# Bank assignment and hand-over for the first chunk's gate inputs, from input projection into the recurrent loop

A Trainium2 kernel in raw Bass, reviewed for correctness before it was run.

## The reference

~~~python
import numpy as np
import jax
import jax.numpy as jnp
def _softmax(x, axis=-1):
    return jax.nn.softmax(x, axis=axis)
def _gelu(x):
    return jax.nn.gelu(x, approximate=True)
def _silu(x):
    return jax.nn.silu(x)
def _sigmoid(x):
    return jax.nn.sigmoid(x)
def _layernorm(x, axis=-1, eps=1e-05):
    m = jnp.mean(x, axis=axis, keepdims=True)
    v = jnp.var(x, axis=axis, keepdims=True)
    return (x - m) / jnp.sqrt(v + eps)
def _scatter_add(tgt, idx, src, axis=0):
    return tgt.at[idx].add(src)
def _segment_sum(src, seg, n):
    return jax.ops.segment_sum(src, seg, n)
kernel_name = 'mk_cond_resid_d4_seqx_r4_45e015'
def setup_inputs(seed: int=0):
    np.random.seed(seed)
    _w = jnp.asarray
    def _rec_inputs():
        import jax
        import jax.numpy as jnp
        _rk = jax.random.key(seed)
        x = -0.000125 + 0.9999 * jax.random.normal(jax.random.fold_in(_rk, 1), (2, 1024, 256), jnp.float32)
        _lenS = 1024 - jax.random.randint(jax.random.fold_in(_rk, 7), (2,), 0, max(1, 1024 // 4) + 1, jnp.int32)
        _lenS2 = 1024 - jax.random.randint(jax.random.fold_in(_rk, 8), (2,), 0, max(1, 1024 // 4) + 1, jnp.int32)
        cond_1024 = 0.00782532 + 1.00527 * jax.random.normal(jax.random.fold_in(_rk, 11), (2, 256), jnp.float32)
        return (x, cond_1024)
    x, cond_1024 = _rec_inputs()
    def _L0_cond_setup():
        import jax, jax.numpy as jnp
        import numpy as np
        B, S, D = (8, 1024, 256)
        H = 16
        HD = D // H
        ACT_DIM = 256
        key = jax.random.key(seed)
        ks = jax.random.split(key, 10)
        s = 0.02
        return {'hidden_states': jax.random.normal(ks[0], (B, S, D), jnp.float32), 'activation': jax.random.normal(ks[1], (B, ACT_DIM), jnp.float32), 'W_q': jax.random.normal(ks[2], (D, D), jnp.float32) * s, 'b_q': jnp.zeros((D,), jnp.float32), 'W_kv': jax.random.normal(ks[3], (ACT_DIM, 2 * D), jnp.float32) * s, 'b_kv': jnp.zeros((2 * D,), jnp.float32), 'no_op_k': jax.random.normal(ks[4], (1, H, 1, HD), jnp.float32) * s, 'no_op_v': jax.random.normal(ks[5], (1, H, 1, HD), jnp.float32) * s, 'W_proj': jax.random.normal(ks[6], (D, D), jnp.float32) * s, 'b_proj': jnp.zeros((D,), jnp.float32)}
    _L0_cond_all = _L0_cond_setup()
    _L0_cond_in = {k: v for k, v in _L0_cond_all.items() if k in ('W_q', 'b_q', 'W_kv', 'b_kv', 'no_op_k', 'no_op_v', 'W_proj', 'b_proj')}
    del _L0_cond_all
    def _L1_cond_setup():
        import jax, jax.numpy as jnp
        import numpy as np
        TOP_K = 2
        N_EXPERTS = 8
        N_SHARED = 1
        EPS = 1e-09
        key = jax.random.key(seed)
        ks = jax.random.split(key, 10)
        B, T, d = (2, 512, 256)
        h_s, h_r, E = (512, 128, N_EXPERTS)
        return {'x': jax.random.normal(ks[0], (B, T, d), jnp.float32), 't_emb': jax.random.normal(ks[1], (B, d), jnp.float32), 'router_w': jax.random.normal(ks[2], (E, d), jnp.float32) * 0.01, 'router_t_w': jax.random.normal(ks[3], (E, d), jnp.float32) * 0.01, 'router_bias': jnp.zeros((E,), jnp.float32), 'sw1': jax.random.normal(ks[4], (h_s, d), jnp.float32) * 0.02, 'sw3': jax.random.normal(ks[5], (h_s, d), jnp.float32) * 0.02, 'sw2': jax.random.normal(ks[6], (d, h_s), jnp.float32) * 0.02, 'rw1': jax.random.normal(ks[7], (E, h_r, d), jnp.float32) * 0.02, 'rw2': jax.random.normal(ks[8], (E, d, h_r), jnp.float32) * 0.02}
    _L1_cond_all = _L1_cond_setup()
    _L1_cond_in = {k: v for k, v in _L1_cond_all.items() if k in ('router_w', 'router_t_w', 'router_bias', 'sw1', 'sw3', 'sw2', 'rw1', 'rw2')}
    del _L1_cond_all
    def _L2_cond_setup():
        import jax, jax.numpy as jnp
        import numpy as np
        B, N, D, C = (32, 64, 256, 256)
        key = jax.random.key(seed)
        k1, k2, k3, k4 = jax.random.split(key, 4)
        scale = 1.0 / np.sqrt(D)
        return {'encoded_utterance': jax.random.normal(k1, (B, D), dtype=jnp.float32), 'element_embeddings': jax.random.normal(k2, (B, N, D), dtype=jnp.float32), 'weight_matrix': jax.random.normal(k3, (2 * D, C), dtype=jnp.float32) * scale, 'W_proj': jax.random.normal(k4, (D, D), dtype=jnp.float32) * scale, 'b_proj': jnp.zeros((D,), dtype=jnp.float32)}
    _L2_cond_all = _L2_cond_setup()
    _L2_cond_in = {k: v for k, v in _L2_cond_all.items() if k in ('weight_matrix', 'W_proj', 'b_proj')}
    del _L2_cond_all
    def _L3_cond_setup():
        import jax, jax.numpy as jnp
        import numpy as np
        import math
        D = 256
        H = 256
        key = jax.random.key(seed)
        k1, k2, k3, k4 = jax.random.split(key, 4)
        x = jax.random.normal(k1, (64, 128, D), dtype=jnp.float32)
        h0 = jax.random.normal(k2, (64, H), dtype=jnp.float32)
        Wx = jax.random.normal(k3, (D, 4 * H), dtype=jnp.float32) / math.sqrt(D)
        Wh = jax.random.normal(k4, (H, 4 * H), dtype=jnp.float32) / math.sqrt(H)
        b = jnp.zeros((4 * H,), dtype=jnp.float32)
        return {'x': x, 'h0': h0, 'Wx': Wx, 'Wh': Wh, 'b': b}
    _L3_cond_all = _L3_cond_setup()
    _L3_cond_in = {k: v for k, v in _L3_cond_all.items() if k in ('Wx', 'Wh', 'b')}
    del _L3_cond_all
    return {'x': x, 'cond_1024': cond_1024, 'L0_cond_W_q': _L0_cond_in['W_q'], 'L0_cond_b_q': _L0_cond_in['b_q'], 'L0_cond_W_kv': _L0_cond_in['W_kv'], 'L0_cond_b_kv': _L0_cond_in['b_kv'], 'L0_cond_no_op_k': _L0_cond_in['no_op_k'], 'L0_cond_no_op_v': _L0_cond_in['no_op_v'], 'L0_cond_W_proj': _L0_cond_in['W_proj'], 'L0_cond_b_proj': _L0_cond_in['b_proj'], 'L1_cond_router_w': _L1_cond_in['router_w'], 'L1_cond_router_t_w': _L1_cond_in['router_t_w'], 'L1_cond_router_bias': _L1_cond_in['router_bias'], 'L1_cond_sw1': _L1_cond_in['sw1'], 'L1_cond_sw3': _L1_cond_in['sw3'], 'L1_cond_sw2': _L1_cond_in['sw2'], 'L1_cond_rw1': _L1_cond_in['rw1'], 'L1_cond_rw2': _L1_cond_in['rw2'], 'L2_cond_weight_matrix': _L2_cond_in['weight_matrix'], 'L2_cond_W_proj': _L2_cond_in['W_proj'], 'L2_cond_b_proj': _L2_cond_in['b_proj'], 'L3_cond_Wx': _L3_cond_in['Wx'], 'L3_cond_Wh': _L3_cond_in['Wh'], 'L3_cond_b': _L3_cond_in['b']}
def reference(x, cond_1024, L0_cond_W_q, L0_cond_b_q, L0_cond_W_kv, L0_cond_b_kv, L0_cond_no_op_k, L0_cond_no_op_v, L0_cond_W_proj, L0_cond_b_proj, L1_cond_router_w, L1_cond_router_t_w, L1_cond_router_bias, L1_cond_sw1, L1_cond_sw3, L1_cond_sw2, L1_cond_rw1, L1_cond_rw2, L2_cond_weight_matrix, L2_cond_W_proj, L2_cond_b_proj, L3_cond_Wx, L3_cond_Wh, L3_cond_b):
    import jax
    import jax.numpy as jnp
    def _L0_cond_ref(hidden_states, activation, W_q, b_q, W_kv, b_kv, no_op_k, no_op_v, W_proj, b_proj):
        import jax, jax.numpy as jnp
        import numpy as np
        B, S, D = (8, 1024, 256)
        H = 16
        HD = D // H
        ACT_DIM = 256
        b = hidden_states.shape[0]
        q = hidden_states @ W_q + b_q
        q = q.reshape(b, -1, H, HD).transpose(0, 2, 1, 3)
        kv = activation @ W_kv + b_kv
        k1, v1 = (kv[:, :D], kv[:, D:])
        k1 = k1.reshape(b, 1, H, HD).transpose(0, 2, 1, 3)
        v1 = v1.reshape(b, 1, H, HD).transpose(0, 2, 1, 3)
        k = jnp.concatenate([jnp.broadcast_to(no_op_k, (b, H, 1, HD)), k1], axis=2)
        v = jnp.concatenate([jnp.broadcast_to(no_op_v, (b, H, 1, HD)), v1], axis=2)
        scores = jnp.einsum('bhsd,bhkd->bhsk', q, k)
        w = jax.nn.softmax(scores, axis=-1)
        attn = jnp.einsum('bhsk,bhkd->bhsd', w, v)
        attn = attn.transpose(0, 2, 1, 3).reshape(b, -1, D)
        out = attn @ W_proj + b_proj
        return out
    def _L1_cond_ref(x, t_emb, router_w, router_t_w, router_bias, sw1, sw3, sw2, rw1, rw2):
        import jax, jax.numpy as jnp
        import numpy as np
        TOP_K = 2
        N_EXPERTS = 8
        N_SHARED = 1
        EPS = 1e-09
        B, T, C = x.shape
        N = B * T
        x_flat = x.reshape(N, C)
        shared_out = jnp.einsum('nh,dh->nd', jax.nn.silu(x_flat @ sw1.T) * (x_flat @ sw3.T), sw2)
        t_bias = t_emb @ router_t_w.T
        t_bias_flat = jnp.broadcast_to(t_bias[:, None, :], (B, T, N_EXPERTS)).reshape(N, N_EXPERTS)
        s = jax.nn.sigmoid((x_flat @ router_w.T + t_bias_flat).astype(jnp.float32))
        sel_scores = s + router_bias
        _, topk_idx = jax.lax.top_k(sel_scores, TOP_K)
        s_sel = jnp.take_along_axis(s, topk_idx, axis=1)
        denom = jnp.sum(s_sel, axis=1, keepdims=True)
        gates = jnp.where(denom > EPS, s_sel / (denom + EPS), 1.0 / TOP_K).astype(x.dtype)
        combine = jnp.sum(gates[:, :, None] * jax.nn.one_hot(topk_idx, N_EXPERTS, dtype=x.dtype), axis=1)
        H = jax.nn.gelu(jnp.einsum('nd,ehd->enh', x_flat, rw1), approximate=False)
        O = jnp.einsum('enh,edh->end', H, rw2)
        routed_out = jnp.einsum('end,ne->nd', O, combine)
        out = (shared_out + routed_out) / (N_SHARED + TOP_K)
        return out.reshape(B, T, C)
    def _L2_cond_ref(encoded_utterance, element_embeddings, weight_matrix, W_proj, b_proj):
        import jax, jax.numpy as jnp
        import numpy as np
        B, N, D, C = (32, 64, 256, 256)
        u = jax.nn.gelu(encoded_utterance @ W_proj + b_proj, approximate=False)
        W_u, W_e = (weight_matrix[:D], weight_matrix[D:])
        logits = (u @ W_u)[:, None, :] + jnp.einsum('bnd,dc->bnc', element_embeddings, W_e)
        return logits
    def _L3_cond_ref(x, h0, Wx, Wh, b):
        import jax, jax.numpy as jnp
        import numpy as np
        import math
        D = 256
        H = 256
        xz = jnp.einsum('ntd,dk->ntk', x, Wx) + b
        c0 = jnp.zeros_like(h0)
        def step(carry, xz_t):
            prev_h, prev_c = carry
            z = xz_t + prev_h @ Wh
            ai, af, ao, ag = jnp.split(z, 4, axis=1)
            i = jax.nn.sigmoid(ai)
            f = jax.nn.sigmoid(af)
            o = jax.nn.sigmoid(ao)
            g = jnp.tanh(ag)
            next_c = f * prev_c + i * g
            next_h = o * jnp.tanh(next_c)
            return ((next_h, next_c), next_h)
        _, hs = jax.lax.scan(step, (h0, c0), jnp.swapaxes(xz, 0, 1))
        return jnp.swapaxes(hs, 0, 1)
    x = x + _L0_cond_ref(x, cond_1024, L0_cond_W_q, L0_cond_b_q, L0_cond_W_kv, L0_cond_b_kv, L0_cond_no_op_k, L0_cond_no_op_v, L0_cond_W_proj, L0_cond_b_proj)
    x = x + _L1_cond_ref(x, cond_1024, L1_cond_router_w, L1_cond_router_t_w, L1_cond_router_bias, L1_cond_sw1, L1_cond_sw3, L1_cond_sw2, L1_cond_rw1, L1_cond_rw2)
    x = x + _L2_cond_ref(cond_1024, x, L2_cond_weight_matrix, L2_cond_W_proj, L2_cond_b_proj)
    x = x + _L3_cond_ref(x, cond_1024, L3_cond_Wx, L3_cond_Wh, L3_cond_b)
    return x
_drawn_inputs = setup_inputs
def setup_inputs(seed=0):
    import zlib
    import numpy as np
    out = dict(_drawn_inputs(seed))
    spreads = {'L0_cond_b_q': (0.0, 0.8),
     'L0_cond_b_kv': (0.0, 0.498),
     'L0_cond_b_proj': (0.0, 0.1),
     'L1_cond_router_bias': (0.0, 0.8),
     'L2_cond_b_proj': (0.0, 0.757),
     'L3_cond_b': (0.0, 2.0)}
    factors = {'L0_cond_W_q': 5.661,
     'L0_cond_no_op_k': 8.0,
     'L0_cond_no_op_v': 8.0,
     'L1_cond_router_w': 8.0,
     'L1_cond_router_t_w': 8.0,
     'L1_cond_sw1': 7.652,
     'L1_cond_sw3': 7.581,
     'L1_cond_sw2': 7.537,
     'L1_cond_rw1': 6.687,
     'L1_cond_rw2': 6.581,
     'L3_cond_Wh': 6.77}
    for name, (base, spread) in spreads.items():
        noise = np.random.default_rng([zlib.crc32(name.encode()), seed]).standard_normal(out[name].shape)
        drawn = base * np.exp(spread * noise) if base else spread * noise
        out[name] = jnp.asarray(drawn.astype(out[name].dtype))
    for name, factor in factors.items():
        out[name] = (out[name] * factor).astype(out[name].dtype)
    return out
~~~

## The kernel before

This version passed the check below.

Parts that the change does not touch are left out, as marked.

~~~python
from contextlib import ExitStack
import concourse.bass as bass
from concourse import mybir
F32 = mybir.dt.float32
ALU = mybir.AluOpType
ACT = mybir.ActivationFunctionType
AX = mybir.AxisListType
P = 128
B, T, D = 2, 1024, 256
C = D // P
HEADS = 16
HS = 512
MS = HS // P
E = 8
G4 = 4 * D
TOP_K = 2
EPS = 1e-9
CT = 256
CHUNKS = T // CT
NT = B * CT
Q = NT // P
HALVES = CT // P
XZ_COLS = 512
NXZ = Q * (G4 // XZ_COLS)
U_COLS = 64
Q_ORDER = tuple(range(0, Q, HALVES)) + tuple(q for q in range(Q) if q % HALVES)
XZ_BANKS = (7, 0, 1, 2, 3, 4)
LIN_BANKS = (4, 7)
U = 8
ITERS = T // U
HU = U // 2
J = 4
HC = D // J
GI, GF, GO, GC = 0, 1, 2, 3
CITERS = CT // U
STORES = 2
UPS = E + 2 * MS
UNITS = MS + E
OUTS = UNITS // 2
JOBS = UPS + C * OUTS
DOWN = 2 * UPS
SIDE_XZ = 2
assert HU == Q and C == 2 and JOBS + C + SIDE_XZ == CITERS
SMALL = {}
def _pack_small():
    at = 0
    for name, width in (("cond", C * B), ("b_q", C), ("b_kv", 2 * C), ("no_k", C), ("no_v", C),
                        ("b_proj", C), ("b_proj2", C), ("router", C * E), ("router_t", C * E),
                        ("router_bias", E), ("head", C * HEADS), ("before", E * E), ("ident", 16)):
        SMALL[name] = (at, at + width)
        at += width
    return at
N_SMALL = _pack_small()
def cond_stack_kernel(nc, x, small, wkv, wq, wproj, moe, wu, we, wproj2, wx, wh, bias_z, y):
    ctx = ExitStack()
    with ctx:
        def sb(name, shape):
            return ctx.enter_context(nc.sbuf_tensor(name, shape, F32))
        def sem(name):
            return ctx.enter_context(nc.semaphore(name))
        xz_dram = nc.dram_tensor("xz_scratch", (B, T, G4), F32).ap()
        comb_dram = nc.dram_tensor("comb_scratch", (CHUNKS, NT * E), F32).ap()
        small_sb = sb("small_sb", [P, N_SMALL])
        wkv_sb = sb("wkv_sb", [P, C, 2 * D])
        wq_sb = sb("wq_sb", [P, C, D])
        wproj_sb = sb("wproj_sb", [P, C, D])
        moe_sb = sb("moe_sb", [P, 2 * JOBS, P])
        wu_sb = sb("wu_sb", [P, C, D])
        we_sb = sb("we_sb", [P, C, D])
        wproj2_sb = sb("wproj2_sb", [P, C, D])
        wx_sb = sb("wx_sb", [P, C, G4])
        wh_sb = sb("wh_sb", [P, C, G4])
        bias_z_sb = sb("bias_z_sb", [P, G4])
        def part(name, pattern=None, **kw):
            ap = small_sb[:, SMALL[name][0]:SMALL[name][1]]
            return ap.rearrange(pattern, **kw) if pattern else ap
        cond = part("cond", "p (c b) -> p c b", c=C)
        b_q = part("b_q")
        b_kv = part("b_kv")
# ... lines 80 to 133 left out
        bank = [ctx.enter_context(nc.psum_tensor(f"bank{n}", [P, 512], F32)) for n in range(8)]
# ... lines 135 to 182 left out
        xz_made = sem("xz_made")
        xz_out = sem("xz_out")
        xz_stored = [sem(f"xz_stored{q}") for q in range(Q)]
        z_if = sem("z_if")
        z_c = sem("z_c")
        z_o = sem("z_o")
        t_if = sem("t_if")
        t_c = sem("t_c")
        t_o = sem("t_o")
        a_if = sem("a_if")
        a_c = sem("a_c")
        a_o = sem("a_o")
        kept = sem("kept")
# ... lines 196 to 213 left out
        def _(sp):
# ... lines 215 to 232 left out
            def gate_inputs(m):
                rows = [sp.snap(m * CT + half * P) for half in range(HALVES)]
                tiles = [sp.snap(m * NXZ + 2 * (at + 1)) for at in range(Q)]
                for at, q in enumerate(Q_ORDER):
                    b, half = q // HALVES, q % HALVES
                    sp.wait_ge(xz_out, tiles[at])
                    if half == 0:
                        for n in range(2):
# ... lines 241 to 253 left out
            def bring(used, n, block_):
                sp.wait_ge(block_used[n], used)
                sp.dma_start(blocks[:, n, :], moe_sb[:, bass.ds(block_, 1), :].rearrange("p a n -> p (a n)")
                             ).then_inc(block_in[n], 16)
            def rounds(i, first, length, job=None):
                with sp.Fori(0, length) as k:
                    at = [sp.snap(i * CT + k * U + (first * U + U + n * HU)) for n in range(2)]
                    used = sp.snap(i * CITERS + k + (first + 1))
                    if job is not None:
                        jobs = sp.snap(i * JOBS + k + (job + 1))
                        block_ = [sp.snap(k * 2 + (2 * job + n)) for n in range(2)]
                    for n in range(2):
                        stage(used, n, at[n])
                        if job is not None:
                            bring(jobs, n, block_[n])
            per_store = CITERS // STORES
            def store(i, piece):
                at, count = sp.snap(i * CT + piece * per_store * U), sp.snap(
                    i * CITERS + ((piece + 1) * per_store + 1))
                sp.wait_ge(added, count)
                sp.dma_start(y[:, :, :, bass.ds(at, per_store * U)],
                             stream[:, :, :, bass.ds(at, per_store * U)]).then_inc(y_stored, 16)
            keep_gates(0)
            sp.wait_ge(comb_stored, 32)
            spread(0)
            for m in range(1, CHUNKS):
                keep_gates(m)
            sp.wait_ge(w_in["up"], 16)
            for n in range(2):
                bring(1, n, n)
            sp.wait_ge(staged_clear, 1)
            gate_inputs(0)
            with sp.Fori(0, CHUNKS - 1) as i:
                chunk_, scaled = sp.snap(i + 1), sp.snap(i * E + E)
                gate_inputs_stored(i)
                sp.wait_ge(w_in["down"], 16)
                sp.wait_ge(comb_stored, 16 * (CHUNKS + 1))
                sp.wait_ge(expert_out, scaled)
                spread(chunk_)
                assert per_store == UPS
                rounds(i, 0, UPS, 1)
                store(i, 0)
                rounds(i, UPS, C * OUTS - 1, UPS + 1)
                rounds(i, JOBS - 1, C + SIDE_XZ)
                jobs = sp.snap(i * JOBS + (JOBS + 1))
                for n in range(2):
                    bring(jobs, n, n)
                store(i, 1)
                used = sp.snap(i * CITERS + CITERS)
                for n in range(2):
                    sp.wait_ge(staged_used[n], used)
                gate_inputs(i + 1)
            gate_inputs_stored(CHUNKS - 1)
            for piece in range(STORES):
                rounds(CHUNKS - 1, piece * per_store, per_store - piece)
                store(CHUNKS - 1, piece)
            sp.wait_ge(y_stored, 16 * STORES * CHUNKS)
        @block.gpsimd
        def _(pool):
            pool.sem_inc(x3_kept, 1)
            for q in range(Q):
                pool.sem_inc(xz_stored[q], 16)
            pool.sem_inc(added, 1)
            pool.sem_inc(comb_stored, 16)
            pool.sem_inc(x1_kept, 1)
            for n in range(2):
                pool.sem_inc(block_used[n], 1)
            pool.sem_inc(expert_taken, 1)
            pool.sem_inc(unit_taken, 1)
            pool.memset(staged[:, :, :, :], 0.0).then_inc(staged_clear, 1)
            with pool.Fori(0, CHUNKS) as i:
                pool.wait_ge(x1_out, i * C + C)
                pool.tensor_copy(stream[:, :, :, bass.ds(i * CT, CT)],
                                 x1[:, :, :].rearrange("p c (b t) -> p c b t", b=B)).then_inc(x1_kept, 1)
            def keep(m):
                pool.wait_ge(x3_out, m * (C * B) + C * B)
                pool.tensor_copy(stream[:, :, :, bass.ds(m * CT, CT)],
                                 x3[:, :, :].rearrange("p c (b t) -> p c b t", b=B)).then_inc(x3_kept, 1)
            def add(m, it):
                pool.wait_ge(x3_kept, m + 2)
                pool.wait_ge(hid, it * U + U + 1)
                out = stream[:, :, :, bass.ds(it * U, U)].rearrange("p c b t -> p (c b) t")
                pool.tensor_tensor(out, out, h_ring[:, :, :, :].rearrange("p u c b -> p (c b) u"),
                                   ALU.add).then_inc(added, 1)
            keep(0)
            with pool.Fori(0, CHUNKS - 1) as i:
                with pool.Fori(0, CITERS) as k:
                    add(i, i * CITERS + k)
                keep(i + 1)
            with pool.Fori(0, CITERS) as k:
                add(CHUNKS - 1, k + (CHUNKS - 1) * CITERS)
        @block.scalar
        def _(act):
            act.wait_ge(w_in["wq"], 16)
            for i in range(1, CHUNKS):
                times = slice(i * CT, (i + 1) * CT)
                act.dma_start(stream[:, :, :, times], x[:, :, :, times]).then_inc(x_in[i], 16)
            act.preload_act_table_set("sigmoid_and_others")
            act.wait_ge(small_in, 16)
            def weigh(i):
                act.wait_ge(d_made, i + 1)
                if i > 0:
                    act.wait_ge(attn_made, i * C)
                for b in range(B):
                    nc.scalar.activation(w1[:, b, :], bank[0][0:HEADS, b * CT:(b + 1) * CT], ACT.Sigmoid,
                                         bias=score_b[:, b:b + 1]).then_inc(w1_out, 1)
            def gate(i):
                act.wait_ge(s_in_out, i + 1)
                if i > 0:
                    act.wait_ge(comb_out, i)
                nc.scalar.activation(s_all[:, :, :].rearrange("p q e -> p (q e)"),
                                     s_in[:, :, :].rearrange("p q e -> p (q e)"), ACT.Sigmoid).then_inc(s_out, 1)
            def shared_gate(m):
                act.wait_ge(up_made, m + 1)
                if m >= 2:
                    act.wait_ge(gated_out, m - 1)
# ... lines 370 to 391 left out
            def steps(it, side=None):
                begun = [act.snap(it * U + u + 2) for u in range(U)]
                for u in range(U):
                    if side and u in side:
                        side[u]()
                    par, now = u % 2, begun[u]
                    act.wait_ge(t_if, now)
                    nc.scalar.activation(if_act[:, par, :, :, 0], t_if_b[:, 0:2, :, 0:B],
                                         ACT.Sigmoid).then_inc(a_if, 1)
                    act.wait_ge(t_c, now)
                    nc.scalar.activation(g_pairs[:, par, :, 1], t_c_b[:, :, 0:B], ACT.Tanh).then_inc(a_c, 1)
                    act.wait_ge(t_o, now)
                    nc.scalar.activation(o_act[:, par, :], t_if_b[:, 2, :, 0:B], ACT.Sigmoid).then_inc(a_o, 1)
                    act.wait_ge(cell, now)
                    nc.scalar.activation(c_tanh[:, par, :], cell_b[:, par, :, 1],
                                         ACT.Tanh).then_inc(cell_tanh, 1)
# ... lines 408 to 433 left out
        def _(dve):
# ... lines 435 to 474 left out
            def route(i):
                if i == 0:
# ... lines 477 to 479 left out
                    dve.wait_ge(term_out, 1)
                else:
                    dve.wait_ge(s_out, i)
                dve.wait_ge(route_made, i + 1)
# ... lines 484 to 497 left out
                step(nc.vector.tensor_tensor(sel[:, :, :], s_all[:, :, :],
                                             router_bias.unsqueeze(1).to_broadcast([P, Q, E]), ALU.add))
                nc.vector.tensor_tensor(beats[:, :, :, :], rivals, own, ALU.is_gt)
                step(nc.vector.tensor_tensor(ties[:, :, :, :], rivals, own, ALU.is_equal))
                step(nc.vector.tensor_tensor(ties[:, :, :, :], ties[:, :, :, :],
                                             before.unsqueeze(1).to_broadcast([P, Q, E, E]), ALU.mult))
                step(nc.vector.tensor_tensor(beats[:, :, :, :], beats[:, :, :, :], ties[:, :, :, :], ALU.add))
                step(nc.vector.tensor_reduce(rank[:, :, :], beats[:, :, :, :], AX.X, ALU.add))
                nc.vector.tensor_scalar(top[:, :, :], rank[:, :, :], float(TOP_K), None, ALU.is_lt)
                step(nc.vector.scalar_tensor_tensor(out=s_top[:, :, :], in0=rank[:, :, :], scalar=float(TOP_K),
                                                    in1=s_all[:, :, :], op0=ALU.is_lt, op1=ALU.mult))
                step(nc.vector.tensor_reduce(den[:, :], s_top[:, :, :], AX.X, ALU.add))
                nc.vector.tensor_scalar(den_ok[:, :], den[:, :], EPS, None, ALU.is_gt)
                step(nc.vector.tensor_scalar(den_eps[:, :], den[:, :], EPS, None, ALU.add))
                nc.vector.tensor_scalar(half_bad[:, :], den_ok[:, :], -1.0 / TOP_K, 1.0 / TOP_K, ALU.mult, ALU.add)
                step(nc.vector.reciprocal(den_inv[:, :], den_eps[:, :]))
                nc.vector.tensor_tensor(comb_b[:, :, :], top[:, :, :],
                                        half_bad[:, :].unsqueeze(2).to_broadcast([P, Q, E]), ALU.mult)
                step(nc.vector.tensor_tensor(inv_ok[:, :], den_inv[:, :], den_ok[:, :], ALU.mult))
                step(nc.vector.tensor_tensor(comb_a[:, :, :], s_top[:, :, :],
                                             inv_ok[:, :].unsqueeze(2).to_broadcast([P, Q, E]), ALU.mult))
                dve.wait_ge(comb_stored, i * 16 + 16)
                nc.vector.tensor_tensor(comb[:, :, :], comb_a[:, :, :], comb_b[:, :, :],
                                        ALU.add).then_inc(comb_out, 1)
                assert done[0] == steps
            def shared_units(m):
                pair = 4 + 2 * (m % 2)
                dve.wait_ge(sig_out, m + 1)
                nc.vector.tensor_tensor(gated[:, m % 2, :], sig[:, m % 2, :], bank[pair][:, :],
                                        ALU.mult).then_inc(gated_out, 1)
                dve.wait_ge(gated_out, m + 1)
                nc.vector.tensor_tensor(hidden[:, m, :], gated[:, m % 2, :], bank[pair + 1][:, :],
                                        ALU.mult).then_inc(shared_out, 1)
            def scale(e):
                nc.vector.tensor_tensor(hidden[:, MS + e, :], hidden[:, MS + e, :], comb_all[:, :, e],
                                        ALU.mult).then_inc(expert_out, 1)
            def layer2(m, c, src):
                nc.vector.scalar_tensor_tensor(out=x2[:, c, :].rearrange("p (b t) -> p b t", b=B),
                                               in0=src[:, :].rearrange("p (b t) -> p b t", b=B),
                                               scalar=1.0 / (1 + TOP_K),
                                               in1=stream[:, c, :, bass.ds(m * CT, CT)], op0=ALU.mult,
                                               op1=ALU.add).then_inc(x2_out, 1)
            def layer3(m, c, src):
                dve.wait_ge(x3_kept, m + 1)
                dve.wait_ge(lin_made, m * C + c + 1)
                for b in range(B):
                    cols = slice(b * CT, (b + 1) * CT)
                    nc.vector.scalar_tensor_tensor(out=x3[:, c, cols], in0=src[:, cols],
                                                   scalar=cond_out[:, c, b:b + 1], in1=x2[:, c, cols],
                                                   op0=ALU.add, op1=ALU.add).then_inc(x3_out, 1)
            def gate_inputs(m, first):
                for n in range(first, NXZ):
                    b = XZ_BANKS[n - first] if first else n % 4
                    q, g = Q_ORDER[n // 2], n % 2
                    cols = slice(g * XZ_COLS, (g + 1) * XZ_COLS)
                    if g == 0:
                        dve.wait_ge(xz_stored[q], m * 16 + 16)
                    dve.wait_ge(xz_made, m * NXZ + n + 1)
                    nc.vector.tensor_tensor(xz_sb[:, q, cols], bank[b][:, :], bias_z_sb[:, cols],
                                            ALU.add).then_inc(xz_out, 1)
            def scale_made(e):
                dve.wait_ge(gelu_out, e + 1)
                scale(e)
            attended(0)
            route(0)
            gates(0)
            shared_units(0)
            attended(1)
            shared_units(1)
            route(1)
            gates(1)
            shared_units(2)
            attended(2)
            shared_units(3)
            route(2)
            gates(2)
            attended(3)
            dve.wait_ge(cond_made, 1)
            nc.vector.tensor_copy(cond_out[:, :, :].rearrange("p c b -> p (c b)"),
                                  bank[3][:, U_COLS + C * B:U_COLS + 2 * C * B]).then_inc(cond_done, 1)
            dve.wait_ge(comb_in, 16)
            for e in range(5):
                scale_made(e)
            route(3)
            for e in range(5, E):
                scale_made(e)
            gates(3)
            dve.wait_ge(x1_kept, CHUNKS + 1)
            for c in range(C):
                dve.wait_ge(moe_made, c + 1)
                layer2(0, c, bank[4 + c])
            dve.wait_ge(w_in["bias_z"], 16)
            dve.wait_ge(cond_done, 1)
            for c in range(C):
                layer3(0, c, bank[LIN_BANKS[c]])
            gate_inputs(0, 0)
            dve.wait_ge(xz_out, NXZ)
            nc.vector.memset(bank[0][:, :], 0.0).then_inc(t_if, 1)
            nc.vector.memset(bank[1][:, :], 0.0).then_inc(t_c, 1)
            nc.vector.memset(bank[2][:, :], 0.0).then_inc(t_o, 1)
            nc.vector.memset(bank[6][:, 0:6 * C * B], 0.0)
            nc.vector.memset(bank[5][:, 0:4 * C * B], 0.0).then_inc(cell, 1)
            nc.vector.tensor_copy(h_ring[:, U - 1, :, :], cond).then_inc(hid, 1)
            def steps(it, side=None):
                added_count = dve.snap(it + 1)
                count = [dve.snap(it * U + u + 1) for u in range(U)]
                for u in range(U):
                    if side and u in side:
                        side[u]()
                    par, now = u % 2, count[u]
                    if u == 0:
                        dve.wait_ge(added, added_count)
                    dve.wait_ge(z_if, now)
                    nc.vector.transpose(bank[3][:, 0:2 * HC], bank[0][:, 0:2 * HC]).then_inc(t_if, 1)
                    dve.wait_ge(z_c, now)
                    nc.vector.transpose(bank[4][:, 0:HC], bank[1][:, 0:HC]).then_inc(t_c, 1)
                    dve.wait_ge(a_if, now)
                    nc.vector.tensor_tensor(if_act[:, par, 0, :, 1], if_act[:, par, 1, :, 0],
                                            cell_b[:, 1 - par, :, 1], ALU.mult).then_inc(kept, 1)
                    dve.wait_ge(z_o, now)
                    nc.vector.transpose(bank[3][:, 2 * HC:3 * HC], bank[2][:, 0:HC]).then_inc(t_o, 1)
                    dve.wait_ge(kept, now)
                    dve.wait_ge(a_c, now)
                    nc.vector.tensor_tensor_scan(cell_b[:, par, :, :].rearrange("p q k -> p (q k)"),
                                                 g_pairs[:, par, :, :].rearrange("p q k -> p (q k)"),
                                                 if_act[:, par, 0, :, :].rearrange("p q k -> p (q k)"), 0.0,
                                                 ALU.mult, ALU.add).then_inc(cell, 1)
                    dve.wait_ge(cell_tanh, now)
                    nc.vector.tensor_tensor(h_ring[:, u, :, :].rearrange("p c b -> p (c b)"), o_act[:, par, :],
                                            c_tanh[:, par, :], ALU.mult).then_inc(hid, 1)
            def job_made(i, k):
                dve.wait_ge(block_used[1], i * JOBS + k + 2)
            with dve.Fori(0, CHUNKS - 1) as i:
                with dve.Fori(0, E) as e:
                    steps(i * CITERS + e)
                with dve.Fori(0, MS) as m:
                    def side_scale(n):
                        def run():
                            dve.wait_ge(side_gelu, i + 1)
                            dve.wait_ge(comb_in, i * 16 + 32)
                            units = hidden[:, bass.ds(m * 2 + (MS + n), 1), :].rearrange("p a n -> p (a n)")
                            nc.vector.tensor_tensor(units, units,
                                                    comb_all[:, :, bass.ds(m * 2 + n, 1)
                                                             ].rearrange("p n a -> p (n a)"),
                                                    ALU.mult).then_inc(expert_out, 1)
                        return run
                    def side_gate():
                        dve.wait_ge(side_sig, i * MS + m + 1)
                        nc.vector.tensor_tensor(gated[:, 0, :], sig[:, 0, :], gate_in[:, :],
                                                ALU.mult).then_inc(side_gated, 1)
                    def take_unit():
                        job_made(i, m * 2 + (E + 1))
                        dve.wait_ge(side_gated, i * MS + m + 1)
                        nc.vector.tensor_tensor(hidden[:, bass.ds(m, 1), :].rearrange("p a n -> p (a n)"),
                                                gated[:, 0, :], bank[7][:, :], ALU.mult).then_inc(unit_taken, 1)
                    steps(i * CITERS + m * 2 + E, {3: side_scale(0), 5: side_scale(1)})
                    steps(i * CITERS + m * 2 + (E + 1), {2: side_gate, U - 1: take_unit})
                for c in range(C):
                    def take_out():
                        job_made(i, UPS + c * OUTS + OUTS - 1)
                        layer2(i + 1, c, bank[7])
                    first = UPS + c * OUTS
                    with dve.Fori(0, OUTS - 1) as k:
                        steps(i * CITERS + k + first)
                    steps(i * CITERS + first + OUTS - 1, {U - 1: take_out})
                for c in range(C):
                    steps(i * CITERS + JOBS + c, {U - 1: lambda: layer3(i + 1, c, bank[7])})
                with dve.Fori(0, SIDE_XZ) as g:
                    def take_xz():
                        dve.wait_ge(xz_stored[Q_ORDER[0]], i * 16 + 32)
                        dve.wait_ge(xz_made, i * NXZ + g + (NXZ + 1))
                        cols = bass.ds(g * XZ_COLS, XZ_COLS)
                        nc.vector.tensor_tensor(xz_sb[:, Q_ORDER[0], cols], bank[7][:, :],
                                                bias_z_sb[:, cols], ALU.add).then_inc(xz_out, 1)
                    steps(i * CITERS + g + (JOBS + C), {U - 1: take_xz})
                gate_inputs(i + 1, SIDE_XZ)
                dve.wait_ge(xz_out, i * NXZ + 2 * NXZ)
            with dve.Fori(0, CITERS) as k:
                steps(k + (CHUNKS - 1) * CITERS)
        @block.tensor
        def _(pe):
# ... lines 679 to 737 left out
            def expert_units(e):
                if e < 4:
                    pe.wait_ge(shared_out, MS - 1 if e < 2 else MS)
                else:
                    pe.wait_ge(gelu_out, e - 3)
                for c in range(C):
# ... lines 744 to 771 left out
            pe.wait_ge(w_in["up"], 16)
            pe.wait_ge(x1_kept, 2)
            pe.wait_ge(term_out, 1)
            shared_units(0)
            attend(1)
            shared_units(1)
            route(1)
            scores(2)
            shared_units(2)
            attend(2)
            shared_units(3)
            route(2)
            scores(3)
            pe.wait_ge(s_in_out, 3)
            pe.wait_ge(w_in["wproj2"], 16)
            for m in range(C):
                for c in range(C):
                    last = nc.tensor.matmul(bank[3][:, U_COLS + m * B:U_COLS + (m + 1) * B],
                                            wproj2_sb[:, c, m * P:(m + 1) * P],
                                            cond[:, c, :], start=(c == 0), stop=(c == C - 1))
            last.then_inc(u_made, 1)
            expert_units(0)
            attend(3)
            expert_units(1)
            pe.wait_ge(w_in["wu"], 16)
            pe.wait_ge(u_out, C)
            for c in range(C):
                for m in range(C):
                    last = nc.tensor.matmul(bank[3][:, U_COLS + (C + c) * B:U_COLS + (C + c + 1) * B],
                                            wu_sb[:, m, c * P:(c + 1) * P],
                                            u_act[:, m, :], start=(m == 0), stop=(m == C - 1))
            last.then_inc(cond_made, 1)
            expert_units(2)
            expert_units(3)
            pe.wait_ge(cond_done, 1)
            expert_units(4)
            route(3)
            for e in range(5, E):
                expert_units(e)
            pe.wait_ge(w_in["down"], 16)
            pe.wait_ge(shared_out, MS)
            pe.wait_ge(gelu_out, 6)
            for c in range(C):
                for k in range(UNITS):
                    if c == 0 and k >= MS:
                        pe.wait_ge(expert_out, k - MS + 1)
                    last = nc.tensor.matmul(bank[4 + c][:, :], moe_sb[:, DOWN + c * UNITS + k, :],
                                            hidden[:, k, :], start=(k == 0), stop=(k == UNITS - 1))
                last.then_inc(moe_made, 1)
            def gate_inputs(m, first):
                for n in range(first, NXZ):
                    q, g = Q_ORDER[n // 2], n % 2
                    b = XZ_BANKS[n - first] if first else n % 4
                    if first == 0 and n >= 4:
                        pe.wait_ge(xz_out, m * NXZ + n - 3)
                    if first and n == first:
                        pe.wait_ge(xz_out, m * NXZ + first)
                    if first and n == first + 1:
                        pe.wait_ge(hid, m * CT + 1)
                    for c in range(C):
                        last = nc.tensor.matmul(bank[b][:, :], x3[:, c, q * P:(q + 1) * P],
                                                wx_sb[:, c, g * XZ_COLS:(g + 1) * XZ_COLS],
                                                start=(c == 0), stop=(c == C - 1))
                    last.then_inc(xz_made, 1)
            pe.wait_ge(w_in["we"], 16)
            pe.wait_ge(w_in["wx"], 16)
            pe.wait_ge(s_in_out, CHUNKS)
            pe.wait_ge(x2_out, C)
            for c in range(C):
                for k in range(C):
                    last = nc.tensor.matmul(bank[LIN_BANKS[c]][:, :], we_sb[:, k, c * P:(c + 1) * P],
                                            x2[:, k, :], start=(k == 0), stop=(k == C - 1))
                last.then_inc(lin_made, 1)
            pe.wait_ge(x3_out, C * B)
            gate_inputs(0, 0)
            wh_v = wh_sb[:, :, :].rearrange("p c (g j m) -> p c g j m", g=4, j=J)
            staged_v = staged[:, :, :, :].rearrange("p n g (j m) -> p n g j m", j=J)
            groups = ((bank[0], GI, GF + 1, z_if, t_if), (bank[1], GC, GC + 1, z_c, t_c),
                      (bank[2], GO, GO + 1, z_o, t_o))
            pe.wait_ge(w_in["wh"], 16)
            def steps(it, side=None):
                count = [pe.snap(it * U + u + 1) for u in range(U)]
                both = pe.snap(it * (16 * B) + 16 * B)
                for u in range(U):
                    now, prev, n, k = count[u], (u - 1) % U, u // HU, u % HU
                    if side:
                        side(u)
                    if k == 0:
                        pe.wait_ge(staged_in[n], both)
                    for z, g0, g1, _, taken in groups:
                        pe.wait_ge(taken, now)
                        for j in range(J):
                            last = nc.tensor.matmul(
                                z[32 * j:32 * j + B, 0:(g1 - g0) * HC].rearrange("p (g m) -> p g m", m=HC),
                                ident[:, k:k + HU + 1:HU], staged_v[:, n, g0:g1, j, :],
                                start=True, stop=False, skip_group_check=True)
                    if k == HU - 1:
                        last.then_inc(staged_used[n], 1)
                    pe.wait_ge(hid, now)
                    for z, g0, g1, made, _ in groups:
                        for c in range(C):
                            for j in range(J):
                                last = nc.tensor.matmul(
                                    z[32 * j:32 * j + B, 0:(g1 - g0) * HC].rearrange("p (g m) -> p g m", m=HC),
                                    h_ring[:, prev, c, :], wh_v[:, c, g0:g1, j, :],
                                    start=False, stop=(c == C - 1), skip_group_check=True)
                        last.then_inc(made, 1)
            def job(u, lhs, rhs, start=True, stop=True, ready=None, count=None, made=None):
                n, tile = u // Q, u % Q
                if tile == 0 and count is not None:
                    pe.wait_ge(block_in[n], count * 16 + 16)
                if u == 0:
                    ready()
                last = nc.tensor.matmul(bank[7][:, tile * P:(tile + 1) * P], lhs(n), rhs(n, tile),
                                        start=start and u == 0, stop=stop and n == 1, skip_group_check=True)
                if tile == Q - 1 and count is not None:
                    last.then_inc(block_used[n], 1)
                elif u == U - 1:
                    last.then_inc(made, 1)
            def brought(n):
                return blocks[:, n, :]
            with pe.Fori(0, CHUNKS - 1) as i:
                def tokens(n, tile):
                    return stream[:, n, tile // HALVES, bass.ds(i * CT + (CT + tile % HALVES * P), P)]
                with pe.Fori(0, E) as e:
                    steps(i * CITERS + e, lambda u: job(
                        u, brought, tokens, count=i * JOBS + e,
                        ready=lambda: pe.wait_ge(expert_taken, i * E + e + 1)))
                with pe.Fori(0, MS) as m:
                    def bank_free():
                        pe.wait_ge(expert_taken, i * E + E + 1)
                        pe.wait_ge(unit_taken, i * MS + m + 1)
                    steps(i * CITERS + m * 2 + E, lambda u: job(
# ... lines 905 to 932 left out
                with pe.Fori(0, SIDE_XZ) as g:
                    def x3_ready():
                        pe.wait_ge(x3_out, i * (C * B) + 2 * C * B)
                        pe.wait_ge(xz_out, i * NXZ + g + NXZ)
                    steps(i * CITERS + g + (JOBS + C), lambda u: job(
                        u, lambda n: x3[:, n, Q_ORDER[0] * P:(Q_ORDER[0] + 1) * P],
                        lambda n, tile: wx_sb[:, n, bass.ds(g * XZ_COLS + tile * P, P)],
                        ready=x3_ready, made=xz_made))
                gate_inputs(i + 1, SIDE_XZ)
                pe.wait_ge(xz_out, i * NXZ + (2 * NXZ - 2))
            with pe.Fori(0, CITERS) as k:
                steps(k + (CHUNKS - 1) * CITERS)
_INS = ("x", "small", "wkv", "wq", "wproj", "moe", "wu", "we", "wproj2", "wx",
        "wh", "bias_z")
def kernel(**inputs):
# ... lines 948 to 1005 left out
    for name in _INS:
        v = np.ascontiguousarray(arrays[name])
        feed[f"in_{name}"] = v
        args.append(nc.dram_tensor(f"in_{name}", v.shape, mybir.dt.from_np(v.dtype), kind="ExternalInput").ap())
    args.append(nc.dram_tensor("out_y", (P, C, B, T), F32, kind="ExternalOutput").ap())
# ... lines 1011 to 1016 left out
~~~

## The change

The first chunk's eight gate-input products each get a PSUM bank of their own through `FIRST_XZ_BANKS`, so TensorE can issue them without waiting for VectorE to drain earlier ones. The three zeroing memsets of the recurrent banks go away, because the first steps overwrite the rows that matter; GpSimd now posts the opening credits on `t_if`, `t_c` and `t_o`. TensorE takes one wait on `xz_out` before the steps, so the recurrence can begin while the last tiles are still being biased and stored. The step loop also waits for `a_c` ahead of `kept`.

~~~diff
--- before.py
+++ after.py
@@ -23,8 +23,9 @@
 XZ_COLS = 512
 NXZ = Q * (G4 // XZ_COLS)
 U_COLS = 64
 Q_ORDER = tuple(range(0, Q, HALVES)) + tuple(q for q in range(Q) if q % HALVES)
+FIRST_XZ_BANKS = (0, 1, 2, 7, 5, 6, 3, 4)
 XZ_BANKS = (7, 0, 1, 2, 3, 4)
 LIN_BANKS = (4, 7)
 U = 8
 ITERS = T // U
@@ -313,8 +314,10 @@
             pool.sem_inc(x3_kept, 1)
             for q in range(Q):
                 pool.sem_inc(xz_stored[q], 16)
             pool.sem_inc(added, 1)
+            for free in (t_if, t_c, t_o):
+                pool.sem_inc(free, 1)
             pool.sem_inc(comb_stored, 16)
             pool.sem_inc(x1_kept, 1)
             for n in range(2):
                 pool.sem_inc(block_used[n], 1)
@@ -546,9 +549,9 @@
                                                    scalar=cond_out[:, c, b:b + 1], in1=x2[:, c, cols],
                                                    op0=ALU.add, op1=ALU.add).then_inc(x3_out, 1)
             def gate_inputs(m, first):
                 for n in range(first, NXZ):
-                    b = XZ_BANKS[n - first] if first else n % 4
+                    b = XZ_BANKS[n - first] if first else FIRST_XZ_BANKS[n]
                     q, g = Q_ORDER[n // 2], n % 2
                     cols = slice(g * XZ_COLS, (g + 1) * XZ_COLS)
                     if g == 0:
                         dve.wait_ge(xz_stored[q], m * 16 + 16)
@@ -591,11 +594,8 @@
             for c in range(C):
                 layer3(0, c, bank[LIN_BANKS[c]])
             gate_inputs(0, 0)
             dve.wait_ge(xz_out, NXZ)
-            nc.vector.memset(bank[0][:, :], 0.0).then_inc(t_if, 1)
-            nc.vector.memset(bank[1][:, :], 0.0).then_inc(t_c, 1)
-            nc.vector.memset(bank[2][:, :], 0.0).then_inc(t_o, 1)
             nc.vector.memset(bank[6][:, 0:6 * C * B], 0.0)
             nc.vector.memset(bank[5][:, 0:4 * C * B], 0.0).then_inc(cell, 1)
             nc.vector.tensor_copy(h_ring[:, U - 1, :, :], cond).then_inc(hid, 1)
             def steps(it, side=None):
@@ -615,10 +615,10 @@
                     nc.vector.tensor_tensor(if_act[:, par, 0, :, 1], if_act[:, par, 1, :, 0],
                                             cell_b[:, 1 - par, :, 1], ALU.mult).then_inc(kept, 1)
                     dve.wait_ge(z_o, now)
                     nc.vector.transpose(bank[3][:, 2 * HC:3 * HC], bank[2][:, 0:HC]).then_inc(t_o, 1)
+                    dve.wait_ge(a_c, now)
                     dve.wait_ge(kept, now)
-                    dve.wait_ge(a_c, now)
                     nc.vector.tensor_tensor_scan(cell_b[:, par, :, :].rearrange("p q k -> p (q k)"),
                                                  g_pairs[:, par, :, :].rearrange("p q k -> p (q k)"),
                                                  if_act[:, par, 0, :, :].rearrange("p q k -> p (q k)"), 0.0,
                                                  ALU.mult, ALU.add).then_inc(cell, 1)
@@ -820,11 +820,9 @@
                 last.then_inc(moe_made, 1)
             def gate_inputs(m, first):
                 for n in range(first, NXZ):
                     q, g = Q_ORDER[n // 2], n % 2
-                    b = XZ_BANKS[n - first] if first else n % 4
-                    if first == 0 and n >= 4:
-                        pe.wait_ge(xz_out, m * NXZ + n - 3)
+                    b = XZ_BANKS[n - first] if first else FIRST_XZ_BANKS[n]
                     if first and n == first:
                         pe.wait_ge(xz_out, m * NXZ + first)
                     if first and n == first + 1:
                         pe.wait_ge(hid, m * CT + 1)
@@ -848,8 +846,9 @@
             staged_v = staged[:, :, :, :].rearrange("p n g (j m) -> p n g j m", j=J)
             groups = ((bank[0], GI, GF + 1, z_if, t_if), (bank[1], GC, GC + 1, z_c, t_c),
                       (bank[2], GO, GO + 1, z_o, t_o))
             pe.wait_ge(w_in["wh"], 16)
+            pe.wait_ge(xz_out, 3)
             def steps(it, side=None):
                 count = [pe.snap(it * U + u + 1) for u in range(U)]
                 both = pe.snap(it * (16 * B) + 16 * B)
                 for u in range(U):
~~~

## The check

The check is the build for the chip, then a run in the instruction-level simulator with its race detector on. The run must end, and the outputs must be finite and agree with the reference within bounds. The ways it can end:

A. it passes
B. a data race: two accesses to the same memory (SBUF, PSUM or DRAM) that nothing orders, a PSUM bank conflict among them
C. a semaphore race: a wait that different increments can meet, or an increment or clear that is not ordered with a wait and can change what the wait sees
D. deadlock or hang: instructions wait on each other for ever, whether the build finds the cycle, the simulator stops, or the run times out
E. NaN or inf turns up in an output or on the way
F. wrong values: finite, but they differ from the reference by more than the check allows
G. a read of memory that was never written or still holds another tile's data, or an access out of bounds
H. the build refuses the kernel: no space, an operand or instruction that the hardware rules do not allow, or a check of the builder such as low-precision accumulation
I. the chip stops the program with an error

## The review, before the run

**Bank 7 at the hand-over (least trust).** `FIRST_XZ_BANKS = (0, 1, 2, 7, 5, 6, 3, 4)` puts product n=3 in bank 7. VectorE drains it with `nc.vector.tensor_tensor(xz_sb[:, q, cols], bank[b][:, :], ...)`, and that instruction raises `xz_out` from 3 to 4.

TensorE issues all eight products with no wait on `xz_out`, then runs `pe.wait_ge(xz_out, 3)` and enters `steps`. Three counts cover the drains of banks 0, 1 and 2 only.

In the first trip (i=0, e=0, u=0) `side(u)` runs before anything else. `job(0)` waits for `block_in[0] >= 16`, which SP's early `bring(1, n, n)` satisfies. Its `ready` waits for `expert_taken >= 1`, which is GpSimd's opening credit. It then writes `bank[7][:, tile * P:(tile + 1) * P]`, columns 0 to 127.

None of these waits depends on the fourth drain. The `staged_in[n]` wait would imply `xz_out >= 4`, because SP waits for `2 * (at + 1)` at `at = 1`, but it comes after `side(u)`. The `hid` wait comes later still. So a TensorE write and a VectorE read of bank 7 are unordered.

In the old code bank 7 held only the linear result before the steps, and `x3_out >= C * B` covered it. The later hand-over waits for `i*NXZ + (2*NXZ - 2)`, six products, which with `XZ_BANKS` covers banks 7, 0, 1 and 2. The matching count here is 4.

By timing, five products' worth of TensorE work separates the fourth drain's start from the job, so values would probably be right. A detector that goes by ordering should still report it. The Trainium skill's PSUM page also calls for semaphore guarding by bank and quadrant, and this is the same bank.

**Other banks of the first projection.**
- Banks 0, 1, 2: each recurrent overwrite follows `xz_out >= 3`. Safe.
- Banks 4 and 7 before the projection: `layer3` reads them, and `pe.wait_ge(x3_out, C * B)` counts all four. Safe.
- Bank 5: its last reader is `layer2`, covered by `x2_out >= C`. Safe.
- Bank 6: the expert reads finish before `scale_made(7)`, and the down product waits for `expert_out` 8. Safe as far as the shown code goes.
- Bank 3: `s_in_out >= CHUNKS` and `cond_done` precede it, as before. Safe.
- VectorE's memsets of banks 5 and 6 follow `dve.wait_ge(xz_out, NXZ)`, and its transposes into banks 3 and 4 follow its own drains. Safe.

**Dropped memsets.** The transposes read 128 partitions, while TensorE refreshes only rows `32*j` to `32*j+1`. The other rows now hold finite products from n=0..2, which fill all 512 columns. After a 32×32 transpose they land in columns that `0:B` slices never read. Later chunks already ran in this state. There is no NaN and no unwritten read.

**Credits.** `t_if`, `t_c` and `t_o` get 1 from GpSimd and 1 per step from VectorE.
- TensorE's first wait is for 1. ScalarE's first wait is for 2, so it needs the first transpose.
- VectorE's first increment follows `z_if`, which follows TensorE's wait on the credit. No wait can be met by the wrong increment, and nothing starves.

**Swapped waits.** `a_c` and `kept` are both still required before the scan, and neither depends on the other being waited for first. Safe.

**Group state and shapes.** Each xz group opens with `start=(c == 0)` and closes on the last c in its own bank. Shapes and dtypes are unchanged.

Chances: A 13%, B 78%, C 3%, D 2%, E 1%, F 1%, G 1%, H 1%, I 0%.

Forecast: B.

## The result

The version failed with a data race.

~~~text
PsumBankConflict: PSUM bank conflict (core 0): DVE READ(bank7) and the earlier PE WRITE(bank7) both use PSUM bank 7, partitions 0-31, and nothing orders them: the earlier instruction is PE instruction #177 and engine DVE is only synchronized with PE instructions through #168. Two engines may not access one 2048-byte PSUM bank within the same 32-partition quadrant at the same time, reads included and whether or not their bytes overlap (here partitions 0-127 on PE and 0-127 on DVE): the bank is one single-ported RAM per partition and the hardware does not arbitrate. On trn2 the NEFF runs to completion and NRT reports TRAINIUM_NC_ERROR_TYPE_PSUM_COLLISION (NRT_EXEC_COMPLETED_WITH_ERR, code 1004), a colliding read can return corrupted data and a colliding Activation or DVE write is mostly dropped; measured for every pairing of a PE write, an Activation read or write and a DVE read or write in one block, clean across quadrants and across banks. Order the two with a semaphore wait, or put them on different banks. (neuron-cc's scheduler fences such pairs, in a pass concourse does not run; Tile serializes the accesses to each PSUM bank.)
Prior Instruction I-3294 :  PE Matmult out=[dt.float32@bank7_set:[[512, 128], [1, 128]]] in=[dt.float32@stream_set:R[PE_tmp_3292][[4096, 128], [1, 128]], dt.float32@blocks_set:[[256, 128], [1, 128]]] start_tensor_calc=True stop_tensor_calc=False tile_size=(128, 128) tile_position=(0, 0) 
Current Instruction I-1381 : DVE TensorTensor wait:S[xz_made]>=4 out=[dt.float32@xz_sb_set+2560:[[4096, 128], [1, 512]]] in=[dt.float32@bank7_set:[[512, 128], [1, 512]], dt.float32@bias_z_sb_set+512:[[1024, 128], [1, 512]]] op=AluOpType.add  update:S[xz_out]++1
~~~

## The repair

A later version passed the same check. Against the failing version:

~~~diff
--- before.py
+++ after.py
@@ -841,19 +841,19 @@
                                             x2[:, k, :], start=(k == 0), stop=(k == C - 1))
                 last.then_inc(lin_made, 1)
             pe.wait_ge(x3_out, C * B)
             gate_inputs(0, 0)
             wh_v = wh_sb[:, :, :].rearrange("p c (g j m) -> p c g j m", g=4, j=J)
             staged_v = staged[:, :, :, :].rearrange("p n g (j m) -> p n g j m", j=J)
             groups = ((bank[0], GI, GF + 1, z_if, t_if), (bank[1], GC, GC + 1, z_c, t_c),
                       (bank[2], GO, GO + 1, z_o, t_o))
             pe.wait_ge(w_in["wh"], 16)
-            pe.wait_ge(xz_out, 3)
+            pe.wait_ge(xz_out, 4)
             def steps(it, side=None):
                 count = [pe.snap(it * U + u + 1) for u in range(U)]
                 both = pe.snap(it * (16 * B) + 16 * B)
                 for u in range(U):
                     now, prev, n, k = count[u], (u - 1) % U, u // HU, u % HU
                     if side:
                         side(u)
                     if k == 0:
                         pe.wait_ge(staged_in[n], both)
~~~

## Why

**The fault.** The new list `FIRST_XZ_BANKS = (0, 1, 2, 7, 5, 6, 3, 4)` gives the first chunk's product n=3 bank 7. Bank 7 is also the bank that every side job writes: `nc.tensor.matmul(bank[7][:, tile * P:(tile + 1) * P], ...)`. The hand-over into the recurrent loop is `pe.wait_ge(xz_out, 3)`. VectorE raises `xz_out` by one for each bank it drains, in order, so a count of 3 covers n=0, 1 and 2, which are banks 0, 1 and 2. Those are the banks TensorE's recurrence matmuls write, and bank 7 is not among them.

**The order of events.** In the first trip of the step loop TensorE calls `side(u)` before its `staged_in`, `taken` and `hid` waits. At u=0 the job waits for `block_in[0]`, which SP's early `bring(1, n, n)` raises. It also waits for `expert_taken`, which GpSimd's opening credit satisfies. Neither depends on the fourth drain, so nothing orders the job's write to bank 7 with VectorE's read of it.

**The message fits.** The VectorE instruction waits for `S[xz_made]>=4` and writes `xz_sb_set+2560`. For n=3, q is `Q_ORDER[1]` = 2 and g is 1, so the offset is 2·1024 + 512 = 2560. The TensorE instruction reads `stream` and `blocks`, writes 128 columns at the start of bank 7, and has `start_tensor_calc=True`. That is the job's u=0 matmul.

The numbering agrees too. If #168 is the second matmul of n=3, which raises `xz_made` to 4, then n=4 to n=7 give eight matmuls, #169 to #176. The first job is then #177.

**Why the old version was safe here.** It used `n % 4`, so the first gate inputs never used bank 7. Its last use before the loop was the linear result, and `pe.wait_ge(x3_out, C * B)` covered that read.

**The repair.** The one changed line is `pe.wait_ge(xz_out, 4)`. The fourth increment comes from the drain of bank 7 itself, so TensorE cannot issue the first job until that read is complete. This is a real ordering edge between the two instructions in the message, so it cures the race and does not merely silence the check. The later hand-over already uses the same reasoning: `i * NXZ + (2 * NXZ - 2)` is six products, which covers bank 7 and banks 0, 1 and 2.

**What had nothing to do with it.** The GpSimd credits on `t_if`, `t_c` and `t_o`, the dropped memsets and the swapped `a_c` and `kept` waits all stay in the version that passed. The removal of the per-product wait stays too, but it did bear on the race: at n=7 that wait asked for an `xz_out` of 4, so with the new banks it would have ordered the fourth drain before the job (not run). The banks drained after the fourth (5, 6, 3, 4) need no count at this point. In the code shown, TensorE's steps and jobs write only banks 0, 1, 2 and 7. VectorE's own later use of banks 3 to 6 follows its `dve.wait_ge(xz_out, NXZ)`.

**Not settled.** The run stopped at the conflict, so whether the outputs would have been wrong was not observed. Moving bank 7 to one of the first three places of the list and keeping the wait at 3 would leave one of banks 0, 1 and 2 uncovered by the hand-over wait (not run).

## On a chip

It could do harm on a chip: by the Trainium skill's PSUM page, a TensorE write that overlaps a VectorE read in one bank and quadrant raises a collision error with status 1004, and the read mostly returns wrong data. By the code, if the job's matmul lands first it also overwrites columns 0 to 127 of the gate-input product before it is biased. Whether the two would meet in time on a chip was not run.

## The review in hindsight

The review named the cause, the two instructions and the repair, and chose the right letter. The deciding step was to ask what three counts cover ("Three counts cover the drains of banks 0, 1 and 2 only") and then to check each wait that stands before the first write to bank 7. It saw that `staged_in` and `hid` come after `side(u)`. Its "The matching count here is 4" is the repair.

The review's claim that bank 7 "held only the linear result before the steps" is too wide, since the shared units used that bank earlier through `bank[pair + 1]`; its last use there was the linear result, so the conclusion stands. A second sentence is flawed: "five products' worth of TensorE work separates the fourth drain's start from the job, so values would probably be right". Only n=4 to n=7, four products, stand between product n=3 and the job.

More to the point, the drain is paced by VectorE. The fourth drain cannot start before the third, and completion of the third is exactly what releases `pe.wait_ge(xz_out, 3)`. So the job can start about when the fourth drain does. The tool lists the TensorE write as the earlier of the two.

## What to carry to other kernels

When a change gives intermediate results new PSUM banks, list every later writer of each bank, side work included, and not only the main loop's banks. For each hand-over wait, turn the count into the set of banks whose readers have finished, and compare it with the banks written before the next wait. A wait that comes after the write in the same engine's stream does not protect that write. PSUM must be guarded by bank and quadrant, so one missing count can be a conflict even when every other bank is covered.
